# A change to a kernel

A Trainium2 kernel in Tile. Each change is traced through the code before it is run; then its result is given, and at the end why.

## The inputs

The reference program's inputs, by name, type and shape:

~~~text
x: float32 [6250, 128]
src: int32 [206250]
dst: int32 [206250]
edge_attr_128: float32 [206250, 128]
L0_gnn_W_w: float32 [128, 128]
L0_gnn_W_b: float32 [128]
L0_gnn_a_w: float32 [256, 1]
L0_gnn_a_b: float32 [1]
L1_gnn_ln_gamma: float32 [128]
L1_gnn_ln_beta: float32 [128]
L1_gnn_phi_w1: float32 [128, 128]
L1_gnn_phi_b1: float32 [128]
L1_gnn_phi_w2: float32 [128, 128]
L1_gnn_phi_b2: float32 [128]
L1_gnn_theta_w: float32 [128, 128]
L1_gnn_theta_b: float32 [128]
L2_gnn_Wl: float32 [128, 128]
L2_gnn_bl: float32 [128]
L2_gnn_Wr: float32 [128, 128]
L2_gnn_br: float32 [128]
L3_gnn_W: float32 [128, 128]
L3_gnn_att_src: float32 [1, 4, 32]
L3_gnn_att_dst: float32 [1, 4, 32]
L3_gnn_bias: float32 [128]
~~~

## The kernel

This version passes the check below. Parts that the changes do not touch are left out, as marked.

~~~python
from contextlib import ExitStack
import concourse.bass as bass
import concourse.tile as tile
from concourse import mybir
from concourse.bass import ds
from concourse.masks import make_identity
from concourse._compat import with_exitstack
F32 = mybir.dt.float32
I32 = mybir.dt.int32
BF16 = mybir.dt.bfloat16
AF = mybir.ActivationFunctionType
ALU = mybir.AluOpType
AX = mybir.AxisListType
N = 6250
D = 128
E = 206250
HEADS = 4
HD = D // HEADS
P = 128
NJ = 49
NP = P * NJ
NT = NP + P
TAIL = N - (NJ - 1) * P
J = 36
NG = -(-E // (P * J))
EP = NG * P * J
K = 4
KM = 12
CJ = 7
NC = NJ // CJ
DW = D + HEADS
EPS = 1e-5
NB = NJ + 1
W = 36
TE = EP // P
CH = -(-TE // P)
TP = CH * P
FAR = -1e30
@with_exitstack
def tile_gnn(ctx: ExitStack, tc: tile.TileContext, t: dict, out: bass.AP):
    nc = tc.nc
    x, src, dst, edge_attr = t["x"], t["src"], t["dst"], t["edge_attr_128"]
    consts = ctx.enter_context(tc.tile_pool(name="consts", bufs=1))
    keep = ctx.enter_context(tc.tile_pool(name="keep", bufs=1))
    dram = ctx.enter_context(tc.tile_pool(name="dram", bufs=1, space=bass.MemoryType.DRAM))
    X = keep.tile([P, NJ, D], F32, name="X")
    H = keep.tile([P, NJ, D], F32, name="H")
    asrc = keep.tile([P, NJ, HEADS], F32, name="asrc")
    adst = keep.tile([P, NJ, HEADS], F32, name="adst")
    amax = keep.tile([P, NJ, HEADS], F32, name="amax")
    nc.vector.memset(X[:, NJ - 1 :, :], 0.0)
    def node_rows(ap, j0, j1):
        return ap[j0 * P : j1 * P].rearrange("(j p) d -> p j d", p=P)
    nc.sync.dma_start(X[:, : NJ - 1, :], node_rows(x, 0, NJ - 1))
    nc.sync.dma_start(X[:TAIL, NJ - 1, :], x[(NJ - 1) * P :])
    top = consts.tile([P, 1], F32, name="top")
    nc.vector.memset(top, 3 * FAR)
    total = consts.tile([P, 1], F32, name="total")
    nc.vector.memset(total, 0.0)
    U = keep.tile([P, NJ, DW], F32, name="U")
    SLD = keep.tile([P, NJ, 2, NB], F32, name="SLD")
    ident = consts.tile([P, P], F32, name="ident")
    make_identity(nc, ident)
    ones = consts.tile([P, P], F32, name="ones")
    nc.vector.memset(ones, 1.0)
    eps = consts.tile([P, 1], F32, name="eps")
    nc.vector.memset(eps, EPS)
    before = consts.tile([P, P], F32, name="before")
    nc.gpsimd.affine_select(out=before, in_=ones, pattern=[[-1, P]], compare_op=ALU.is_gt,
                            fill=0.0, base=0, channel_multiplier=1)
    spare_i = consts.tile([P, 1], I32, name="spare_i")
    nc.gpsimd.iota(spare_i, pattern=[[0, 1]], base=NP, channel_multiplier=1)
    spare = consts.tile([P, 1], F32, name="spare")
    nc.vector.tensor_copy(spare, spare_i)
    node_i = consts.tile([P, NJ], I32, name="node_i")
    nc.gpsimd.iota(node_i, pattern=[[P, NJ]], base=0, channel_multiplier=1)
    pad = consts.tile([P, NJ], F32, name="pad")
    nc.vector.tensor_scalar(pad, node_i, float(N), FAR, op0=ALU.is_ge, op1=ALU.mult)
    def weight(name):
        w = consts.tile([D, D], F32, name="w_" + name)
        nc.scalar.dma_start(w, t[name])
        return w
    def row(ap, name, n=D):
        r = consts.tile([P, n], F32, name="r_" + name)
        nc.scalar.dma_start(r, bass.AP(tensor=ap.tensor, offset=ap.offset, ap=[[0, P], [1, n]]))
        return r
    w0 = weight("L0_gnn_W_w")
    b0 = row(t["L0_gnn_W_b"], "b0")
# ... lines 89 to 93 left out
    w1 = weight("L1_gnn_phi_w1")
    b1 = consts.tile([D, 1], F32, name="b1")
    nc.scalar.dma_start(b1, t["L1_gnn_phi_b1"].rearrange("(d o) -> d o", o=1))
    w2 = weight("L1_gnn_phi_w2")
    b2 = row(t["L1_gnn_phi_b2"], "b2")
# ... lines 99 to 106 left out
    w3 = consts.tile([D, D], F32, name="w3")
# ... lines 108 to 110 left out
    def tables(name, width, n):
        return [dram.tile([NT, width], F32, name=f"{name}{k}") for k in range(n)]
    t0h = dram.tile([NP, D], F32, name="t0h")
    t0p = dram.tile([NP, 1], F32, name="t0p")
    t0q = dram.tile([NP, 1], F32, name="t0q")
    t1x = dram.tile([NP, D], F32, name="t1x")
    t2x = dram.tile([NP, DW], F32, name="t2x")
    t3h = dram.tile([NP, DW], F32, name="t3h")
    t3a = dram.tile([NP, HEADS], F32, name="t3a")
    t3d = dram.tile([NP, 2 * HEADS], F32, name="t3d")
    sums = [tables("s0_", D, K), tables("s1_", D, K), tables("s2_", DW, K), tables("s3_", DW, K)]
    maxima = tables("m3_", HEADS, KM)
    edge_e = dram.tile([NG, P, J], F32, name="edge_e")
    to_src = dram.tile([NG, P, J], I32, name="to_src")
    to_dst = dram.tile([NG, P, J], I32, name="to_dst")
    zero = consts.tile([P, 10 * DW], F32, name="zero")
    nc.vector.memset(zero, 0.0)
    for layer in sums:
        for tab in layer:
# ... lines 130 to 133 left out
            )
    def of_group(ap, g):
        return ap[ds(g, 1)].rearrange("o p j -> (o p) j")
    src_g = src.rearrange("(g p j) -> g p j", p=P, j=J)
    dst_g = dst.rearrange("(g p j) -> g p j", p=P, j=J)
    attr_g = edge_attr.rearrange("(g p j) d -> g p (j d)", p=P, j=J)
    def chunk(ap, c):
        return node_rows(ap, c * CJ, (c + 1) * CJ)
    def cols(c):
        return slice(c * CJ, (c + 1) * CJ)
    def spread(col, w=D):
        return col[:, :, None].to_broadcast([P, CJ, w])
    def along(r, w=D):
        return r[:, None, :].to_broadcast([P, CJ, w])
    def centred(pool, v):
        mean = pool.tile([P, CJ], F32, name="mean")
        nc.vector.tensor_reduce(mean, v, AX.X, ALU.add)
        nc.vector.tensor_scalar_mul(mean, mean, 1.0 / D)
        d = pool.tile([P, CJ, D], F32, name="centred")
        nc.vector.tensor_sub(d, v, spread(mean))
        sq = pool.tile([P, CJ, D], F32, name="sq")
        nc.scalar.activation(sq, d, AF.Square)
        r = pool.tile([P, CJ], F32, name="rstd")
        nc.vector.tensor_reduce(r, sq, AX.X, ALU.add)
        nc.scalar.activation(r, r, AF.Sqrt, bias=eps, scale=1.0 / D)
        nc.vector.reciprocal(r, r)
        return d, r
    def norm_relu(pool, v, to):
        d, r = centred(pool, v)
        nc.vector.scalar_tensor_tensor(to, d, 0.0, spread(r), op0=ALU.max, op1=ALU.mult)
    def transposed(pool, psum, v, name):
        o = pool.tile([D, CJ, P], F32, name=name)
        for a in range(0, CJ, 4):
            n = min(4, CJ - a)
            ps = psum.tile([D, 4, P], F32, name="tr")
            for i in range(n):
                nc.tensor.transpose(ps[:, i, :], v[:, a + i, :], ident)
            nc.scalar.copy(o[:, a : a + n, :], ps[:, :n, :])
        return o
    def linear(psum, pairs, to, bias):
        for a in range(0, CJ, 4):
            n = min(4, CJ - a)
            ps = psum.tile([P, 4, D], F32, name="lin")
# ... lines 177 to 185 left out
    def summed(pool, layer, c, width):
        acc = pool.tile([P, CJ, width], F32, name="acc")
        nc.sync.dma_start(acc, chunk(layer[0], c))
        for k in range(1, len(layer)):
            part = pool.tile([P, CJ, width], F32, name="part", bufs=3)
            nc.sync.dma_start(part, chunk(layer[k], c))
            nc.vector.tensor_add(acc, acc, part)
        return acc
    def load_indices(pool, g, *which):
        got = []
        for i, ap in enumerate(which):
            v = pool.tile([P, J], I32, name=f"index{i}")
            nc.sync.dma_start(v, of_group(ap, g))
            got.append(v)
        return got
    def as_float(pool, v, name):
        f = pool.tile([P, J], F32, name=name)
        nc.vector.tensor_copy(f, v)
        return f
    def gather(to, table, idx, c):
        nc.gpsimd.indirect_dma_start(
            out=to, out_offset=None, in_=table,
            in_offset=bass.IndirectOffsetOnAxis(ap=idx[:, c : c + 1], axis=0))
    def scatter(table, idx, c, what, add=True):
        more = {"compute_op": ALU.add} if add else {}
        nc.gpsimd.indirect_dma_start(
            out=table, out_offset=bass.IndirectOffsetOnAxis(ap=idx[:, c : c + 1], axis=0),
            in_=what, in_offset=None, **more)
    def across(psum, idx_f, c0, n):
        ps = psum.tile([P, 4, P], F32, name="across")
        for i in range(n):
            nc.tensor.transpose(ps[:, i, :], idx_f[:, c0 + i : c0 + i + 1].to_broadcast([P, P]), ident)
        return ps
    def same(pool, psum, idx_f, c0, n, op=ALU.is_equal):
        ps = across(psum, idx_f, c0, n)
        s = pool.tile([P, 4, P], F32, name="same")
        nc.vector.tensor_tensor(s[:, :n, :], ps[:, :n, :],
                                idx_f[:, c0 : c0 + n, None].to_broadcast([P, n, P]), op)
        return s
    row1_i = consts.tile([P, P], I32, name="row1_i")
    nc.gpsimd.iota(row1_i, pattern=[[1, P]], base=1, channel_multiplier=0)
    row1 = consts.tile([P, P], BF16, name="row1")
    nc.vector.tensor_copy(row1, row1_i)
    flag = consts.tile([1, 1], I32, name="flag")
    with tc.tile_pool(name="s", bufs=1) as sc:
        def filled(name, shape, pattern, base=0, mult=0, dt=BF16):
            o = sc.tile(shape, dt, name=name)
            with tc.tile_pool(name="si", bufs=1) as short:
                v = short.tile(shape, I32, name="iota_i")
                nc.gpsimd.iota(v, pattern=pattern, base=base, channel_multiplier=mult)
                nc.vector.tensor_copy(o, v)
            return o
        of_block = filled("of_block", [P, NJ, W], [[1, NJ], [0, W]])
        of_slot = filled("of_slot", [P, P, W], [[1, P], [0, W]])
        block = filled("block", [P, NJ], [[1, NJ]], dt=F32)
        later = sc.tile([P, P], BF16, name="later")
# ... lines 242 to 244 left out
        up = sc.tile([P, 2 * W], BF16, name="up")
        nc.vector.memset(up[:, :W], 0.0)
        nc.vector.memset(up[:, W:], 1.0)
        own = sc.tile([NJ, NJ, W], BF16, name="own")
# ... lines 249 to 251 left out
        ones_b = sc.tile([P, P], BF16, name="ones_b")
        nc.vector.memset(ones_b, 1.0)
        tab = sc.tile([P, 4, TP], BF16, name="tab")
        t0 = sc.tile([P, NJ], F32, name="t0")
        t0_i = sc.tile([P, NJ], I32, name="t0_i")
        wrong = sc.tile([P, 1], F32, name="wrong")
        with tc.tile_pool(name="sl", bufs=1) as load, tc.tile_pool(
            name="slp", bufs=2, space=bass.MemoryType.PSUM
        ) as psum:
            full = (TE // P) * P
            rest = TE - full
            def tiles_of(name, ap, shift):
                v = load.tile([P, CH, P], I32, name=name)
# ... lines 265 to 272 left out
                f = load.tile([P, CH, P], F32, name=name + "_f")
# ... lines 274 to 280 left out
            last_i = load.tile([P, CH], I32, name="last_i")
            nc.vector.tensor_single_scalar(last_i, dst_v[:, :, P - 1], 7, op=ALU.logical_shift_right)
            last = load.tile([P, CH], F32, name="last")
            nc.vector.tensor_copy(last, last_i)
            pads = load.tile([P, CH], F32, name="pads")
            nc.vector.tensor_scalar(pads, dst_f[:, :, P - 1], float(N), 64.0, op0=ALU.is_ge, op1=ALU.mult)
            nc.vector.tensor_add(last, last, pads)
            less = load.tile([P, NJ, CH], F32, name="less")
            nc.vector.tensor_tensor(less, last[:, None, :].to_broadcast([P, NJ, CH]),
                                    block[:, :, None].to_broadcast([P, NJ, CH]), ALU.is_lt)
            n_less = load.tile([P, NJ], F32, name="n_less")
            nc.vector.tensor_reduce(n_less, less, AX.X, ALU.add)
            ps = psum.tile([P, NJ], F32, name="t0p")
# ... lines 294 to 296 left out
            val = load.tile([P, TP], I32, name="val")
            tmp = load.tile([P, TP], I32, name="tmp")
            for i, f in enumerate((src_f, dst_f)):
                for c in range(0, CH, 4):
                    n = min(4, CH - c)
                    pt = psum.tile([P, 4, P], F32, name="pt")
# ... lines 303 to 309 left out
                if i == 1:
                    far = load.tile([P, TP], BF16, name="far")
                    nc.vector.tensor_scalar(far, val, float(N), 64.0, op0=ALU.is_ge, op1=ALU.mult)
                    nc.vector.tensor_add(tab[:, 3, :], tab[:, 3, :], far)
        placed = sc.tile([P, NJ], F32, name="placed")
        with tc.tile_pool(name="sw", bufs=2) as pool, tc.tile_pool(
            name="sp", bufs=1, space=bass.MemoryType.PSUM
        ) as psum:
            for B in range(NJ):
                t = nc.values_load(t0_i[0:1, B : B + 1], engines=[mybir.EngineType.DVE],
                                   min_val=0, max_val=TP - W)
                win = pool.tile([P, 4, W], BF16, name="win")
                nc.vector.tensor_copy(win, tab[:, :, ds(t, W)])
                a = pool.tile([P, W], BF16, name="a")
                nc.vector.tensor_scalar(a, win[:, 3, :], float(B), 64.0, op0=ALU.not_equal, op1=ALU.mult)
                nc.vector.tensor_add(a, a, win[:, 2, :])
                q = pool.tile([P, NB, W], BF16, name="q")
                nc.vector.tensor_tensor(q[:, :NJ, :], of_block, a[:, None, :].to_broadcast([P, NJ, W]),
                                        ALU.is_equal)
                pc = psum.tile([NJ, W], F32, name="pc", bufs=2)
                for k in range(W):
                    nc.tensor.matmul(pc, q[:, :NJ, k], up[:, W - k : 2 * W - k], start=(k == 0), stop=(k == W - 1))
                cum = pool.tile([NJ, W], BF16, name="cum")
                nc.scalar.copy(cum, pc)
                cums = pool.tile([NJ, NJ, W], BF16, name="cums")
                nc.vector.tensor_mul(cums, own, cum[:, None, :].to_broadcast([NJ, NJ, W]))
                pick = pool.tile([P, NJ, W], BF16, name="pick")
                for b in range(0, NJ, 14):
                    n = min(14, NJ - b)
                    pr = psum.tile([P, 14, W], F32, name="pr", bufs=4)
# ... lines 340 to 342 left out
                rank = pool.tile([P, W], F32, name="rank")
# ... lines 344 to 347 left out
                slot = pool.tile([P, W], BF16, name="slot")
                nc.vector.scalar_tensor_tensor(slot, over, float(-P), rank, op0=ALU.mult, op1=ALU.add)
                f = pool.tile([P, 2, NB, W], BF16, name="f")
                for i in range(2):
                    nc.vector.tensor_mul(f[:, i], q, win[:, i, None, :].to_broadcast([P, NB, W]))
                at = pool.tile([P, P, W], BF16, name="at")
                nc.vector.tensor_tensor(at, of_slot, slot[:, None, :].to_broadcast([P, P, W]), ALU.is_equal)
                pf = psum.tile([P, 2, NB], F32, name="pf", bufs=2)
                for k in range(W):
                    nc.tensor.matmul(pf, at[:, :, k], f[:, :, :, k], start=(k == 0), stop=(k == W - 1))
                nc.scalar.copy(SLD[:, B], pf)
                has = pool.tile([P, NB], F32, name="has")
                nc.vector.tensor_single_scalar(has, SLD[:, B, 1, :], 0.0, op=ALU.is_gt)
                nc.vector.tensor_reduce(placed[:, B : B + 1], has, AX.X, ALU.add)
            both = sc.tile([P, 2], F32, name="both")
            nc.vector.tensor_reduce(both[:, 0:1], placed, AX.X, ALU.add)
            nc.vector.tensor_copy(both[:, 1:2], wrong)
            pa = psum.tile([P, 2], F32, name="pa", tag="pc", bufs=2)
# ... lines 366 to 370 left out
    def onehot(to, A, B, b, field):
        nc.vector.tensor_scalar(to, row1, SLD[:, B, field, b : b + 1], None, op0=ALU.is_equal)
    def bins_of(A):
        return [(B, A) for B in range(NJ)] + [(A, NJ)]
    def gather_mean(Y, to):
        with tc.tile_pool(name="gm1", bufs=1) as once, tc.tile_pool(name="gm", bufs=3) as pool, tc.tile_pool(
            name="gmp", bufs=3, space=bass.MemoryType.PSUM
        ) as psum:
            hi = once.tile([P, NJ, D + 1], BF16, name="hi")
            mid = once.tile([P, NJ, D], BF16, name="mid")
            lo = once.tile([P, NJ, D], BF16, name="lo")
            nc.vector.memset(hi[:, :, D:], 1.0)
            for c in range(NC):
                r = pool.tile([P, CJ, D], F32, name="r")
                nc.vector.tensor_copy(hi[:, cols(c), :D], Y[:, cols(c), :])
                nc.vector.tensor_sub(r, Y[:, cols(c), :], hi[:, cols(c), :D])
                nc.vector.tensor_copy(mid[:, cols(c), :], r)
                nc.vector.tensor_sub(r, r, mid[:, cols(c), :])
                nc.vector.tensor_copy(lo[:, cols(c), :], r)
            for A in range(NJ):
                pu = psum.tile([P, D + 1], F32, name="pu", bufs=2)
                bins = bins_of(A)
                for g in range(0, NB, 4):
                    some = bins[g : g + 4]
                    n = len(some)
                    so = pool.tile([P, 4, P], BF16, name="so")
                    do = pool.tile([P, 4, P], BF16, name="do")
                    pn = psum.tile([P, 4, P], F32, name="pn", bufs=4)
                    for i, (B, b) in enumerate(some):
                        nc.vector.tensor_scalar(so[:, i, :], row1, SLD[:, B, 0, b : b + 1], None, op0=ALU.is_equal)
                        nc.vector.tensor_scalar(do[:, i, :], row1, SLD[:, B, 1, b : b + 1], None, op0=ALU.is_equal)
                    for i in range(n):
                        nc.tensor.matmul(pn[:, i, :], do[:, i, :], so[:, i, :], start=True, stop=True)
                    many = pool.tile([P, 4, P], BF16, name="many")
                    nc.scalar.copy(many[:, :n, :], pn[:, :n, :])
                    for i, (B, b) in enumerate(some):
                        first, last = g + i == 0, g + i == NB - 1
                        nc.tensor.matmul(pu, many[:, i, :], hi[:, B, :], start=first, stop=False)
                        nc.tensor.matmul(pu[:, :D], many[:, i, :], mid[:, B, :], start=False, stop=False)
                        nc.tensor.matmul(pu[:, :D], many[:, i, :], lo[:, B, :], start=False, stop=last)
                nc.scalar.copy(to[:, A, : D + 1], pu)
    def layers(fast):
        with tc.tile_pool(name="n0", bufs=2) as pool, tc.tile_pool(
            name="n0p", bufs=2, space=bass.MemoryType.PSUM
        ) as psum:
            ps = psum.tile([D, D], F32, name="w3ps", bufs=1)
            nc.tensor.transpose(ps, w3r, ident)
            nc.scalar.copy(w3, ps)
            for c in range(NC):
                y = pool.tile([P, CJ, D], F32, name="y")
                norm_relu(pool, X[:, cols(c), :], y)
                yT = transposed(pool, psum, y, "yT")
                h = pool.tile([P, CJ, D], F32, name="h")
                linear(psum, [(yT, w0)], h, b0)
                nc.sync.dma_start(chunk(t0h, c), h)
                for r, table in ((a0s, t0p), (a0d, t0q)):
                    pr = pool.tile([P, CJ, D], F32, name="prod")
                    nc.vector.tensor_mul(pr, h, along(r))
                    v = pool.tile([P, CJ], F32, name="val")
# ... lines 430 to 435 left out
        with tc.tile_pool(name="e0", bufs=2) as pool, tc.tile_pool(
            name="e0p", bufs=4, space=bass.MemoryType.PSUM
        ) as psum:
            with tc.For_i(0, NG, 1) as g:
                si, di = load_indices(pool, g, src_g, dst_g)
                pe = pool.tile([P, J], F32, name="pe")
                qe = pool.tile([P, J], F32, name="qe")
# ... lines 443 to 445 left out
                for v, where, name in ((si, to_src, "s"), (di, to_dst, "d")):
                    f = as_float(pool, v, "f" + name)
                    count = pool.tile([P, J], F32, name="count" + name)
# ... lines 449 to 453 left out
                    move = pool.tile([P, J], F32, name="move" + name)
# ... lines 455 to 457 left out
                    to = pool.tile([P, J], I32, name="to" + name)
                    nc.vector.tensor_copy(to, move)
                    nc.sync.dma_start(of_group(where, g), to)
                e = pool.tile([P, J], F32, name="e")
# ... lines 462 to 464 left out
                m = pool.tile([P, 1], F32, name="m")
                nc.vector.tensor_reduce(m, e, AX.X, ALU.max)
                nc.vector.tensor_max(top, top, m)
        with tc.tile_pool(name="g0", bufs=1) as pool, tc.tile_pool(
            name="g0p", bufs=1, space=bass.MemoryType.PSUM
        ) as psum:
            ps = psum.tile([P, P], F32, name="topT")
# ... lines 472 to 474 left out
        with tc.tile_pool(name="f0", bufs=2) as pool, tc.tile_pool(
            name="f0p", bufs=3, space=bass.MemoryType.PSUM
        ) as psum:
            with tc.For_i(0, NG, 1) as g:
                si, di, to = load_indices(pool, g, src_g, dst_g, to_src)
                w = pool.tile([P, J], F32, name="w")
# ... lines 481 to 483 left out
                z = pool.tile([P, 1], F32, name="z")
                nc.vector.tensor_reduce(z, w, AX.X, ALU.add)
                nc.vector.tensor_add(total, total, z)
                for c in range(0, J, 4):
                    hd = pool.tile([P, 4, D], F32, name="hd", bufs=5)
# ... lines 489 to 491 left out
                    s = pool.tile([P, 4, P], F32, name="weighted")
# ... lines 493 to 495 left out
                    po = psum.tile([P, 4, D], F32, name="po")
                    for i in range(4):
                        nc.tensor.matmul(po[:, i, :], s[:, i, :], hd[:, i, :], start=True, stop=True)
                    o = pool.tile([P, 4, D], F32, name="o", bufs=3)
# ... lines 500 to 502 left out
        with tc.tile_pool(name="n1", bufs=2) as pool, tc.tile_pool(
            name="n1p", bufs=1, space=bass.MemoryType.PSUM
        ) as psum:
            ps = psum.tile([P, 1], F32, name="all")
            nc.tensor.matmul(ps, ones, total, start=True, stop=True)
            nc.vector.reciprocal(total, ps)
            for c in range(NC):
# ... lines 510 to 512 left out
                y = pool.tile([P, CJ, D], F32, name="y")
# ... lines 514 to 519 left out
                nc.sync.dma_start(chunk(t1x, c), n)
        with tc.tile_pool(name="e1", bufs=2) as pool, tc.tile_pool(
            name="e1p", bufs=1, space=bass.MemoryType.PSUM
        ) as psum:
            with tc.For_i(0, NG, 1) as g:
                si, di, to = load_indices(pool, g, src_g, dst_g, to_src)
                f = as_float(pool, si, "f")
                for c in range(0, J, 4):
                    ea = pool.tile([P, 4, D], F32, name="ea", bufs=4)
                    nc.sync.dma_start(ea, of_group(attr_g, g)[:, c * D : (c + 4) * D])
                    xs = pool.tile([P, 4, D], F32, name="xs", bufs=4)
                    xd = pool.tile([P, 4, D], F32, name="xd", bufs=5)
                    for i in range(4):
                        gather(xs[:, i, :], t1x, si, c + i)
                        gather(xd[:, i, :], t1x, di, c + i)
                    nc.vector.tensor_add(ea, ea, xs)
                    nc.vector.tensor_add(ea, ea, xd)
                    pT = psum.tile([D, 4, P], F32, name="pT", bufs=2)
                    for i in range(4):
                        nc.tensor.transpose(pT[:, i, :], ea[:, i, :], ident)
                    sT = pool.tile([D, 4, P], F32, name="sT")
                    nc.scalar.activation(sT, pT, AF.Silu)
                    ph = psum.tile([D, 4, P], F32, name="ph")
                    nc.tensor.matmul(ph, w1, sT, start=True, stop=True)
                    hT = pool.tile([D, 4, P], F32, name="hT")
                    nc.scalar.activation(hT, ph, AF.Silu, bias=b1)
                    pt = psum.tile([P, 4, D], F32, name="pt", bufs=2)
                    for i in range(4):
                        nc.tensor.matmul(pt[:, i, :], hT[:, i, :], w2, start=True, stop=True)
                    msg = pool.tile([P, 4, D], F32, name="msg")
                    nc.vector.tensor_add(msg, pt, b2[:, None, :].to_broadcast([P, 4, D]))
                    nc.vector.tensor_mul(msg, msg, xd)
                    s = same(pool, psum, f, c, 4)
                    po = psum.tile([P, 4, D], F32, name="po", bufs=2)
                    for i in range(4):
                        nc.tensor.matmul(po[:, i, :], s[:, i, :], msg[:, i, :], start=True, stop=True)
                    o = pool.tile([P, 4, D], F32, name="o", bufs=3)
                    nc.scalar.copy(o, po)
                    for i in range(4):
                        scatter(sums[1][(c + i) % K], to, c + i, o[:, i, :])
        with tc.tile_pool(name="n2", bufs=2) as pool, tc.tile_pool(
            name="n2p", bufs=2, space=bass.MemoryType.PSUM
        ) as psum:
            for c in range(NC):
                acc = summed(pool, sums[1], c, D)
# ... lines 565 to 567 left out
                o = pool.tile([P, CJ, D], F32, name="o")
# ... lines 569 to 573 left out
                if not fast:
                    yo = pool.tile([P, CJ, DW], F32, name="yo")
# ... lines 576 to 578 left out
        if fast:
            gather_mean(H, U)
        else:
            with tc.tile_pool(name="e2", bufs=2) as pool, tc.tile_pool(
                name="e2p", bufs=3, space=bass.MemoryType.PSUM
            ) as psum:
                with tc.For_i(0, NG, 1) as g:
                    si, di, to = load_indices(pool, g, src_g, dst_g, to_src)
                    f = as_float(pool, si, "f")
                    for c in range(0, J, 3):
                        xd = pool.tile([P, 3, DW], F32, name="xd", bufs=5)
# ... lines 590 to 592 left out
                        po = psum.tile([P, 3, DW], F32, name="po")
                        for i in range(3):
                            nc.tensor.matmul(po[:, i, :], s[:, i, :], xd[:, i, :], start=True, stop=True)
                        o = pool.tile([P, 3, DW], F32, name="o", bufs=3)
# ... lines 597 to 599 left out
        with tc.tile_pool(name="n3", bufs=2) as pool, tc.tile_pool(
            name="n3p", bufs=2, space=bass.MemoryType.PSUM
        ) as psum:
            for c in range(NC):
                acc = U[:, cols(c), :DW] if fast else summed(pool, sums[2], c, DW)
                deg = pool.tile([P, CJ], F32, name="deg")
                nc.vector.tensor_scalar_max(deg, acc[:, :, D], 1.0)
                nc.vector.reciprocal(deg, deg)
                mean = pool.tile([P, CJ, D], F32, name="agg")
# ... lines 609 to 611 left out
                o = pool.tile([P, CJ, D], F32, name="o")
                linear(psum, [(xT, wl), (mT, wr)], o, bl)
                nc.vector.tensor_scalar_max(o, o, 0.0)
                sq = pool.tile([P, CJ, D], F32, name="sq")
                nc.scalar.activation(sq, o, AF.Square)
                nr = pool.tile([P, CJ], F32, name="nr")
# ... lines 618 to 624 left out
                y = pool.tile([P, CJ, D], F32, name="y")
# ... lines 626 to 629 left out
                for r, to in ((att_s, asrc), (att_d, adst)):
                    pr = pool.tile([P, CJ, D], F32, name="prod")
# ... lines 632 to 634 left out
                ho = pool.tile([P, CJ, DW], F32, name="ho")
# ... lines 636 to 642 left out
        with tc.tile_pool(name="e3", bufs=2) as pool, tc.tile_pool(
            name="e3p", bufs=3, space=bass.MemoryType.PSUM
        ) as psum:
            with tc.For_i(0, NG, 1) as g:
                si, di, to = load_indices(pool, g, src_g, dst_g, to_dst)
                f = as_float(pool, di, "f")
                for c in range(0, J, 4):
                    av = pool.tile([P, 4, HEADS], F32, name="av", bufs=5)
                    cur = pool.tile([P, 4, HEADS], F32, name="cur", bufs=5)
# ... lines 652 to 656 left out
                    out_of = pool.tile([P, 4, P], F32, name="out_of")
# ... lines 658 to 660 left out
                    for i in range(4):
                        pa = psum.tile([P, HEADS, P], F32, name="pa")
                        for h in range(HEADS):
                            nc.tensor.transpose(pa[:, h, :], av[:, i, h : h + 1].to_broadcast([P, P]), ident)
                        b = pool.tile([P, HEADS, P], F32, name="b")
                        nc.vector.tensor_add(b, pa, out_of[:, i, None, :].to_broadcast([P, HEADS, P]))
                        m = pool.tile([P, HEADS], F32, name="m", bufs=4)
                        nc.vector.tensor_reduce(m, b, AX.X, ALU.max)
                        new = pool.tile([P, HEADS], F32, name="new", bufs=6)
                        nc.vector.tensor_max(new, m, cur[:, i, :])
                        scatter(maxima[(c + i) % KM], to, c + i, new, add=False)
        with tc.tile_pool(name="m3", bufs=3) as pool:
            def leaky(v):
                nc.vector.scalar_tensor_tensor(v, v, 0.2, v, op0=ALU.mult, op1=ALU.max)
            nc.vector.tensor_copy(amax, asrc)
            for tab in maxima:
                part = pool.tile([P, NJ, HEADS], F32, name="part")
# ... lines 678 to 681 left out
            both = pool.tile([P, NJ, 2 * HEADS], F32, name="both", bufs=1)
# ... lines 683 to 685 left out
        with tc.tile_pool(name="f3", bufs=2) as pool, tc.tile_pool(
            name="f3p", bufs=3, space=bass.MemoryType.PSUM
        ) as psum:
            with tc.For_i(0, NG, 1) as g:
                si, di, to = load_indices(pool, g, src_g, dst_g, to_dst)
                f = as_float(pool, di, "f")
                for c in range(0, J, 3):
                    hs = pool.tile([P, 3, DW], F32, name="hs", bufs=5)
                    ad = pool.tile([P, 3, 2 * HEADS], F32, name="ad", bufs=5)
# ... lines 695 to 697 left out
                    al = pool.tile([P, 3, HEADS], F32, name="al")
# ... lines 699 to 709 left out
                    po = psum.tile([P, 3, DW], F32, name="po")
                    for i in range(3):
                        nc.tensor.matmul(po[:, i, :], s[:, i, :], hs[:, i, :], start=True, stop=True)
                    o = pool.tile([P, 3, DW], F32, name="o", bufs=3)
# ... lines 714 to 716 left out
        with tc.tile_pool(name="n4", bufs=2) as pool:
            for c in range(NC):
                acc = summed(pool, sums[3], c, DW)
                al = pool.tile([P, CJ, HEADS], F32, name="al")
# ... lines 721 to 724 left out
                den = pool.tile([P, CJ, HEADS], F32, name="den")
                nc.vector.tensor_add(den, acc[:, :, D:], al)
                nc.vector.reciprocal(den, den)
                o = pool.tile([P, CJ, D], F32, name="o")
                def heads(v):
                    return v.rearrange("p j (h o) -> p j h o", h=HEADS)
                def per_head(v):
                    return v[:, :, :, None].to_broadcast([P, CJ, HEADS, HD])
# ... lines 733 to 745 left out
_INS = [
# ... lines 747 to 751 left out
def kernel(**inputs):
# ... lines 753 to 757 left out
    for name in _INS:
# ... lines 759 to 765 left out
        args[name] = nc.dram_tensor(f"in_{name}_dram", a.shape, mybir.dt.from_np(a.dtype),
                                    kind="ExternalInput").ap()
    out = nc.dram_tensor("out_0_dram", (N, D), F32, kind="ExternalOutput").ap()
# ... lines 769 to 773 left out
~~~

## The check

Each version is built for the chip and then run in the instruction-level simulator with its race detector on. The run must end, and the outputs must be finite and agree with the reference within bounds. A version can fail by a data race, a semaphore race, a deadlock, NaN or inf, wrong values, a read of memory that it has not written, or a refusal by the build. The simulator fills memory that was never written with NaN and refuses most reads of bytes that still belong to an earlier tile. Tile gives a tile its slot at its first write; tiles of one tag take their slots in the order in which the code first writes them, while other ready work may be reordered; a deadlock over slots is found when the kernel is built.

## Change 1, to the kernel above

~~~diff
--- before.py
+++ after.py
@@ -57,7 +57,7 @@
     nc.vector.memset(top, 3 * FAR)
     total = consts.tile([P, 1], F32, name="total")
     nc.vector.memset(total, 0.0)
-    U = keep.tile([P, NJ, DW], F32, name="U")
+    EID = keep.tile([P, NJ, NB], I32, name="EID")
     SLD = keep.tile([P, NJ, 2, NB], F32, name="SLD")
     ident = consts.tile([P, P], F32, name="ident")
     make_identity(nc, ident)
@@ -120,12 +120,14 @@
     t3d = dram.tile([NP, 2 * HEADS], F32, name="t3d")
     sums = [tables("s0_", D, K), tables("s1_", D, K), tables("s2_", DW, K), tables("s3_", DW, K)]
     maxima = tables("m3_", HEADS, KM)
+    sf = dram.tile([NP, DW], F32, name="sf")
+    rowA = dram.tile([NJ, 2, NB, P], BF16, name="rowA")
     edge_e = dram.tile([NG, P, J], F32, name="edge_e")
     to_src = dram.tile([NG, P, J], I32, name="to_src")
     to_dst = dram.tile([NG, P, J], I32, name="to_dst")
     zero = consts.tile([P, 10 * DW], F32, name="zero")
     nc.vector.memset(zero, 0.0)
-    for layer in sums:
+    def clear(layer):
         for tab in layer:
             w = tab.shape[1]
             nc.scalar.dma_start(
@@ -185,7 +187,7 @@
                                      bias[:, None, :].to_broadcast([P, n, D]))
     def summed(pool, layer, c, width):
         acc = pool.tile([P, CJ, width], F32, name="acc")
-        nc.sync.dma_start(acc, chunk(layer[0], c))
+        nc.sync.dma_start(acc, chunk(layer[0], c)[:, :, :width])
         for k in range(1, len(layer)):
             part = pool.tile([P, CJ, width], F32, name="part", bufs=3)
             nc.sync.dma_start(part, chunk(layer[k], c))
@@ -226,6 +228,12 @@
     nc.gpsimd.iota(row1_i, pattern=[[1, P]], base=1, channel_multiplier=0)
     row1 = consts.tile([P, P], BF16, name="row1")
     nc.vector.tensor_copy(row1, row1_i)
+    row1_f = consts.tile([P, P], F32, name="row1_f")
+    nc.vector.tensor_copy(row1_f, row1_i)
+    node1_i = consts.tile([P, 1], I32, name="node1_i")
+    nc.gpsimd.iota(node1_i, pattern=[[0, 1]], base=1, channel_multiplier=1)
+    node1 = consts.tile([P, 1], F32, name="node1")
+    nc.vector.tensor_copy(node1, node1_i)
     flag = consts.tile([1, 1], I32, name="flag")
     with tc.tile_pool(name="s", bufs=1) as sc:
         def filled(name, shape, pattern, base=0, mult=0, dt=BF16):
@@ -237,6 +245,11 @@
             return o
         of_block = filled("of_block", [P, NJ, W], [[1, NJ], [0, W]])
         of_slot = filled("of_slot", [P, P, W], [[1, P], [0, W]])
+        of_tile = filled("of_tile", [P, NB, W], [[0, NB], [1, W]], base=1)
+        edge = sc.tile([P, 1], F32, name="edge")
+        edge_i = sc.tile([P, 1], I32, name="edge_i")
+        nc.gpsimd.iota(edge_i, pattern=[[0, 1]], base=0, channel_multiplier=1)
+        nc.vector.tensor_copy(edge, edge_i)
         block = filled("block", [P, NJ], [[1, NJ]], dt=F32)
         later = sc.tile([P, P], BF16, name="later")
         nc.vector.memset(later, -1.0)
@@ -254,6 +267,7 @@
         tab = sc.tile([P, 4, TP], BF16, name="tab")
         t0 = sc.tile([P, NJ], F32, name="t0")
         t0_i = sc.tile([P, NJ], I32, name="t0_i")
+        base = sc.tile([P, NJ], F32, name="base")
         wrong = sc.tile([P, 1], F32, name="wrong")
         with tc.tile_pool(name="sl", bufs=1) as load, tc.tile_pool(
             name="slp", bufs=2, space=bass.MemoryType.PSUM
@@ -294,6 +308,7 @@
             nc.tensor.matmul(ps, ones, n_less, start=True, stop=True)
             nc.vector.tensor_scalar_min(t0, ps, float(TP - W))
             nc.vector.tensor_copy(t0_i, t0)
+            nc.vector.tensor_scalar(base, t0, 1.0, float(P), op0=ALU.subtract, op1=ALU.mult)
             val = load.tile([P, TP], I32, name="val")
             tmp = load.tile([P, TP], I32, name="tmp")
             for i, f in enumerate((src_f, dst_f)):
@@ -347,15 +362,29 @@
                 nc.vector.tensor_sub(q[:, B, :], q[:, B, :], over)
                 slot = pool.tile([P, W], BF16, name="slot")
                 nc.vector.scalar_tensor_tensor(slot, over, float(-P), rank, op0=ALU.mult, op1=ALU.add)
-                f = pool.tile([P, 2, NB, W], BF16, name="f")
+                f = pool.tile([P, 4, NB, W], BF16, name="f")
                 for i in range(2):
                     nc.vector.tensor_mul(f[:, i], q, win[:, i, None, :].to_broadcast([P, NB, W]))
+                nc.gpsimd.tensor_tensor(f[:, 2], q, of_tile, ALU.mult)
+                nc.scalar.activation(f[:, 3], q, AF.Copy, scale=edge)
                 at = pool.tile([P, P, W], BF16, name="at")
                 nc.vector.tensor_tensor(at, of_slot, slot[:, None, :].to_broadcast([P, P, W]), ALU.is_equal)
-                pf = psum.tile([P, 2, NB], F32, name="pf", bufs=2)
+                pf = psum.tile([P, 4, NB], F32, name="pf", bufs=1)
                 for k in range(W):
                     nc.tensor.matmul(pf, at[:, :, k], f[:, :, :, k], start=(k == 0), stop=(k == W - 1))
-                nc.scalar.copy(SLD[:, B], pf)
+                got = pool.tile([P, 4, NB], F32, name="got")
+                nc.scalar.copy(got, pf)
+                nc.vector.tensor_copy(SLD[:, B], got[:, :2])
+                e = pool.tile([P, NB], F32, name="e")
+                nc.vector.scalar_tensor_tensor(e, got[:, 2], float(P), got[:, 3], op0=ALU.mult, op1=ALU.add)
+                nc.vector.tensor_scalar(EID[:, B], e, base[:, B : B + 1], 0.0, op0=ALU.add, op1=ALU.max)
+                pg = psum.tile([2 * NB, P], F32, name="pg", bufs=1)
+                nc.tensor.transpose(pg, got[:, :2].rearrange("p f b -> p (f b)"), ident)
+                gr = pool.tile([2 * NB, P], BF16, name="gr")
+                nc.scalar.copy(gr, pg)
+                for i in range(2):
+                    nc.sync.dma_start(rowA[:, i, B, :], gr[i * NB : i * NB + NJ])
+                    nc.sync.dma_start(rowA[B, i, NJ : NJ + 1, :], gr[i * NB + NJ : (i + 1) * NB])
                 has = pool.tile([P, NB], F32, name="has")
                 nc.vector.tensor_single_scalar(has, SLD[:, B, 1, :], 0.0, op=ALU.is_gt)
                 nc.vector.tensor_reduce(placed[:, B : B + 1], has, AX.X, ALU.add)
@@ -368,25 +397,80 @@
             nc.vector.tensor_single_scalar(both[:, 1:2], pa[:, 1:2], 0.0, op=ALU.is_equal)
             nc.vector.tensor_mul(flag, both[0:1, 0:1], both[0:1, 1:2])
     good = nc.values_load(flag[0:1, 0:1], min_val=0, max_val=1)
-    def onehot(to, A, B, b, field):
-        nc.vector.tensor_scalar(to, row1, SLD[:, B, field, b : b + 1], None, op0=ALU.is_equal)
+    def parts(pool, Y, T):
+        for c in range(NC):
+            r = pool.tile([P, CJ, D], F32, name="r")
+            nc.vector.tensor_copy(T[:, 0, cols(c), :D], Y[:, cols(c), :])
+            nc.vector.tensor_sub(r, Y[:, cols(c), :], T[:, 0, cols(c), :D])
+            nc.vector.tensor_copy(T[:, 1, cols(c), :D], r)
+            nc.vector.tensor_sub(r, r, T[:, 1, cols(c), :D])
+            nc.vector.tensor_copy(T[:, 2, cols(c), :D], r)
+    def ends(pool, rows, b0, n, fields):
+        o = pool.tile([P, len(fields), n, P], BF16, name="ends", bufs=3)
+        for i, f in enumerate(fields):
+            r = rows[f, b0 : b0 + n, :]
+            nc.sync.dma_start(o[:, i], bass.AP(tensor=r.tensor, offset=r.offset, ap=[[0, P], [1, n * P]]))
+        nc.vector.tensor_scalar(o, o, node1, None, op0=ALU.is_equal)
+        return o
     def bins_of(A):
         return [(B, A) for B in range(NJ)] + [(A, NJ)]
+    def edge_mlp(Y, to):
+        with tc.tile_pool(name="em1", bufs=1) as once, tc.tile_pool(name="em", bufs=2) as pool, tc.tile_pool(
+            name="emp", bufs=2, space=bass.MemoryType.PSUM
+        ) as psum:
+            T = once.tile([P, 3, NJ, D], BF16, name="T")
+            with tc.tile_pool(name="em2", bufs=2) as short:
+                parts(short, Y, T)
+            for A in range(NJ):
+                pu = psum.tile([P, D], F32, name="pu", bufs=1)
+                bins = bins_of(A)
+                for g in range(0, NB, 4):
+                    some = bins[g : g + 4]
+                    n = len(some)
+                    ea = pool.tile([P, 4, D], F32, name="ea", bufs=6)
+                    for i, (B, b) in enumerate(some):
+                        gather(ea[:, i, :], edge_attr, EID[:, B], b)
+                    ob = ends(pool, rowA[A], g, n, (0, 1))
+                    pd = psum.tile([P, 4, D], F32, name="pd")
+                    for i, (B, b) in enumerate(some):
+                        for k in range(3):
+                            nc.tensor.matmul(pd[:, i, :], ob[:, 1, i, :], T[:, k, B, :], start=(k == 0), stop=(k == 2))
+                    xd = pool.tile([P, 4, D], F32, name="xd", bufs=3)
+                    nc.scalar.copy(xd[:, :n, :], pd[:, :n, :])
+                    nc.vector.tensor_add(ea[:, :n, :], ea[:, :n, :], xd[:, :n, :])
+                    pT = psum.tile([D, 4, P], F32, name="pT")
+                    for k in range(3):
+                        nc.tensor.matmul(pT[:, :n, :], T[:, k, A, :], ob[:, 0], start=(k == 0), stop=False)
+                    for i in range(n):
+                        nc.tensor.matmul(pT[:, i, :], ea[:, i, :], ident, start=False, stop=(i == n - 1))
+                    sT = pool.tile([D, 4, P], F32, name="sT")
+                    nc.scalar.activation(sT[:, :n, :], pT[:, :n, :], AF.Silu)
+                    ph = psum.tile([D, 4, P], F32, name="ph", bufs=1)
+                    nc.tensor.matmul(ph[:, :n, :], w1, sT[:, :n, :], start=True, stop=True)
+                    hT = pool.tile([D, 4, P], F32, name="hT")
+                    nc.scalar.activation(hT[:, :n, :], ph[:, :n, :], AF.Silu, bias=b1)
+                    pt = psum.tile([P, 4, D], F32, name="pt")
+                    for i in range(n):
+                        nc.tensor.matmul(pt[:, i, :], hT[:, i, :], w2, start=True, stop=True)
+                    msg = pool.tile([P, 4, D], F32, name="msg")
+                    nc.vector.tensor_add(msg[:, :n, :], pt[:, :n, :], b2[:, None, :].to_broadcast([P, n, D]))
+                    nc.vector.tensor_mul(msg[:, :n, :], msg[:, :n, :], xd[:, :n, :])
+                    s = pool.tile([P, 4, P], F32, name="at")
+                    for i, (B, b) in enumerate(some):
+                        nc.vector.tensor_scalar(s[:, i, :], row1_f, SLD[:, B, 0, b : b + 1], None, op0=ALU.is_equal)
+                    for i in range(n):
+                        nc.tensor.matmul(pu, s[:, i, :], msg[:, i, :], start=(g + i == 0), stop=(g + i == NB - 1))
+                o = pool.tile([P, D], F32, name="o")
+                nc.scalar.copy(o, pu)
+                nc.sync.dma_start(to[A * P : (A + 1) * P, :D], o)
     def gather_mean(Y, to):
         with tc.tile_pool(name="gm1", bufs=1) as once, tc.tile_pool(name="gm", bufs=3) as pool, tc.tile_pool(
             name="gmp", bufs=3, space=bass.MemoryType.PSUM
         ) as psum:
-            hi = once.tile([P, NJ, D + 1], BF16, name="hi")
-            mid = once.tile([P, NJ, D], BF16, name="mid")
-            lo = once.tile([P, NJ, D], BF16, name="lo")
-            nc.vector.memset(hi[:, :, D:], 1.0)
-            for c in range(NC):
-                r = pool.tile([P, CJ, D], F32, name="r")
-                nc.vector.tensor_copy(hi[:, cols(c), :D], Y[:, cols(c), :])
-                nc.vector.tensor_sub(r, Y[:, cols(c), :], hi[:, cols(c), :D])
-                nc.vector.tensor_copy(mid[:, cols(c), :], r)
-                nc.vector.tensor_sub(r, r, mid[:, cols(c), :])
-                nc.vector.tensor_copy(lo[:, cols(c), :], r)
+            T = once.tile([P, 3, NJ, D + 1], BF16, name="T")
+            nc.vector.memset(T[:, :, :, D:], 0.0)
+            nc.vector.memset(T[:, 0, :, D:], 1.0)
+            parts(pool, Y, T)
             for A in range(NJ):
                 pu = psum.tile([P, D + 1], F32, name="pu", bufs=2)
                 bins = bins_of(A)
@@ -405,11 +489,16 @@
                     nc.scalar.copy(many[:, :n, :], pn[:, :n, :])
                     for i, (B, b) in enumerate(some):
                         first, last = g + i == 0, g + i == NB - 1
-                        nc.tensor.matmul(pu, many[:, i, :], hi[:, B, :], start=first, stop=False)
-                        nc.tensor.matmul(pu[:, :D], many[:, i, :], mid[:, B, :], start=False, stop=False)
-                        nc.tensor.matmul(pu[:, :D], many[:, i, :], lo[:, B, :], start=False, stop=last)
-                nc.scalar.copy(to[:, A, : D + 1], pu)
+                        for k in range(3):
+                            nc.tensor.matmul(pu, many[:, i, :], T[:, k, B, :], start=first and k == 0,
+                                             stop=last and k == 2)
+                o = pool.tile([P, D + 1], F32, name="o")
+                nc.scalar.copy(o, pu)
+                nc.sync.dma_start(to[A * P : (A + 1) * P, : D + 1], o)
     def layers(fast):
+        for i, layer in enumerate(sums):
+            if not fast or i in (0, 3):
+                clear(layer)
         with tc.tile_pool(name="n0", bufs=2) as pool, tc.tile_pool(
             name="n0p", bufs=2, space=bass.MemoryType.PSUM
         ) as psum:
@@ -517,51 +606,55 @@
                 nc.vector.tensor_mul(d, d, spread(r))
                 nc.vector.tensor_mul(d, d, along(gamma))
                 nc.vector.tensor_add(n, d, along(beta))
-                nc.sync.dma_start(chunk(t1x, c), n)
-        with tc.tile_pool(name="e1", bufs=2) as pool, tc.tile_pool(
-            name="e1p", bufs=1, space=bass.MemoryType.PSUM
-        ) as psum:
-            with tc.For_i(0, NG, 1) as g:
-                si, di, to = load_indices(pool, g, src_g, dst_g, to_src)
-                f = as_float(pool, si, "f")
-                for c in range(0, J, 4):
-                    ea = pool.tile([P, 4, D], F32, name="ea", bufs=4)
-                    nc.sync.dma_start(ea, of_group(attr_g, g)[:, c * D : (c + 4) * D])
-                    xs = pool.tile([P, 4, D], F32, name="xs", bufs=4)
-                    xd = pool.tile([P, 4, D], F32, name="xd", bufs=5)
-                    for i in range(4):
-                        gather(xs[:, i, :], t1x, si, c + i)
-                        gather(xd[:, i, :], t1x, di, c + i)
-                    nc.vector.tensor_add(ea, ea, xs)
-                    nc.vector.tensor_add(ea, ea, xd)
-                    pT = psum.tile([D, 4, P], F32, name="pT", bufs=2)
-                    for i in range(4):
-                        nc.tensor.transpose(pT[:, i, :], ea[:, i, :], ident)
-                    sT = pool.tile([D, 4, P], F32, name="sT")
-                    nc.scalar.activation(sT, pT, AF.Silu)
-                    ph = psum.tile([D, 4, P], F32, name="ph")
-                    nc.tensor.matmul(ph, w1, sT, start=True, stop=True)
-                    hT = pool.tile([D, 4, P], F32, name="hT")
-                    nc.scalar.activation(hT, ph, AF.Silu, bias=b1)
-                    pt = psum.tile([P, 4, D], F32, name="pt", bufs=2)
-                    for i in range(4):
-                        nc.tensor.matmul(pt[:, i, :], hT[:, i, :], w2, start=True, stop=True)
-                    msg = pool.tile([P, 4, D], F32, name="msg")
-                    nc.vector.tensor_add(msg, pt, b2[:, None, :].to_broadcast([P, 4, D]))
-                    nc.vector.tensor_mul(msg, msg, xd)
-                    s = same(pool, psum, f, c, 4)
-                    po = psum.tile([P, 4, D], F32, name="po", bufs=2)
-                    for i in range(4):
-                        nc.tensor.matmul(po[:, i, :], s[:, i, :], msg[:, i, :], start=True, stop=True)
-                    o = pool.tile([P, 4, D], F32, name="o", bufs=3)
-                    nc.scalar.copy(o, po)
-                    for i in range(4):
-                        scatter(sums[1][(c + i) % K], to, c + i, o[:, i, :])
+                if not fast:
+                    nc.sync.dma_start(chunk(t1x, c), n)
+        if fast:
+            edge_mlp(H, sf)
+        else:
+            with tc.tile_pool(name="e1", bufs=2) as pool, tc.tile_pool(
+                name="e1p", bufs=1, space=bass.MemoryType.PSUM
+            ) as psum:
+                with tc.For_i(0, NG, 1) as g:
+                    si, di, to = load_indices(pool, g, src_g, dst_g, to_src)
+                    f = as_float(pool, si, "f")
+                    for c in range(0, J, 4):
+                        ea = pool.tile([P, 4, D], F32, name="ea", bufs=4)
+                        nc.sync.dma_start(ea, of_group(attr_g, g)[:, c * D : (c + 4) * D])
+                        xs = pool.tile([P, 4, D], F32, name="xs", bufs=4)
+                        xd = pool.tile([P, 4, D], F32, name="xd", bufs=5)
+                        for i in range(4):
+                            gather(xs[:, i, :], t1x, si, c + i)
+                            gather(xd[:, i, :], t1x, di, c + i)
+                        nc.vector.tensor_add(ea, ea, xs)
+                        nc.vector.tensor_add(ea, ea, xd)
+                        pT = psum.tile([D, 4, P], F32, name="pT", bufs=2)
+                        for i in range(4):
+                            nc.tensor.transpose(pT[:, i, :], ea[:, i, :], ident)
+                        sT = pool.tile([D, 4, P], F32, name="sT")
+                        nc.scalar.activation(sT, pT, AF.Silu)
+                        ph = psum.tile([D, 4, P], F32, name="ph")
+                        nc.tensor.matmul(ph, w1, sT, start=True, stop=True)
+                        hT = pool.tile([D, 4, P], F32, name="hT")
+                        nc.scalar.activation(hT, ph, AF.Silu, bias=b1)
+                        pt = psum.tile([P, 4, D], F32, name="pt", bufs=2)
+                        for i in range(4):
+                            nc.tensor.matmul(pt[:, i, :], hT[:, i, :], w2, start=True, stop=True)
+                        msg = pool.tile([P, 4, D], F32, name="msg")
+                        nc.vector.tensor_add(msg, pt, b2[:, None, :].to_broadcast([P, 4, D]))
+                        nc.vector.tensor_mul(msg, msg, xd)
+                        s = same(pool, psum, f, c, 4)
+                        po = psum.tile([P, 4, D], F32, name="po", bufs=2)
+                        for i in range(4):
+                            nc.tensor.matmul(po[:, i, :], s[:, i, :], msg[:, i, :], start=True, stop=True)
+                        o = pool.tile([P, 4, D], F32, name="o", bufs=3)
+                        nc.scalar.copy(o, po)
+                        for i in range(4):
+                            scatter(sums[1][(c + i) % K], to, c + i, o[:, i, :])
         with tc.tile_pool(name="n2", bufs=2) as pool, tc.tile_pool(
             name="n2p", bufs=2, space=bass.MemoryType.PSUM
         ) as psum:
             for c in range(NC):
-                acc = summed(pool, sums[1], c, D)
+                acc = summed(pool, [sf] if fast else sums[1], c, D)
                 nc.vector.tensor_add(acc, acc, H[:, cols(c), :])
                 nc.scalar.activation(acc, acc, AF.Silu)
                 aT = transposed(pool, psum, acc, "aT")
@@ -577,7 +670,7 @@
                     nc.vector.memset(yo[:, :, D:], 1.0)
                     nc.sync.dma_start(chunk(t2x, c), yo)
         if fast:
-            gather_mean(H, U)
+            gather_mean(H, sf)
         else:
             with tc.tile_pool(name="e2", bufs=2) as pool, tc.tile_pool(
                 name="e2p", bufs=3, space=bass.MemoryType.PSUM
@@ -601,7 +694,7 @@
             name="n3p", bufs=2, space=bass.MemoryType.PSUM
         ) as psum:
             for c in range(NC):
-                acc = U[:, cols(c), :DW] if fast else summed(pool, sums[2], c, DW)
+                acc = summed(pool, [sf] if fast else sums[2], c, DW)
                 deg = pool.tile([P, CJ], F32, name="deg")
                 nc.vector.tensor_scalar_max(deg, acc[:, :, D], 1.0)
                 nc.vector.reciprocal(deg, deg)
~~~

### Trace

1. Inventory, in diff order.
   - `U` leaves `keep`; `EID` [P,49,50] I32 enters. DRAM gains `sf` [NP,132] F32 and `rowA` [49,2,50,P] BF16. The clearing loop becomes `clear(layer)`.
   - `summed` slices its first load to `width`. New consts: `row1_f`, `node1_i`, `node1`.
   - Scratch pool `s` gains `of_tile`, `edge`, `edge_i`, `base`.
   - The bin loop widens `f` to four fields and `pf` to [P,4,50] with bufs=1. It adds `got`, `e`, `pg`, `gr`, the `EID` write and the `rowA` stores.
   - `parts`, `ends` and `edge_mlp` are new. `gather_mean` packs hi/mid/lo in `T` and stores to DRAM.
   - `layers` clears selected sums. The fast path replaces e1 by `edge_mlp(H, sf)`, and n2 and n3 read `sf`.

2. PSUM banks. In `sp`, `pc` takes 2, `pr` 4 (14*36*4 = 2016 bytes), `pf` 1 (200*4 = 800 bytes) and `pg` 1 (512 bytes), so 8. `pa` shares tag `pc`. In `emp`, `pu` 1, `pd` 2, `pT` 2, `ph` 1, `pt` 2 make 8. In `gmp`, 2+4 = 6. Exactly full twice, never over.

3. SBUF in the bin loop, bytes per partition.
   - `keep`: 25088*2 + 784*3 + 9800 + 19600 = 81928.
   - `s`: 3528+9216+3600+196+256+144+3528+256+13312, plus small tiles, is about 34300.
   - One `sw` buffer: 288+72+3600+72+3528+3528+144+72+14400+9216+800+200+256+200, about 36400; two make about 73000.
   - Sum about 189200 of about 208 KiB, leaving about 23600 for `consts`. Printed `consts` are `zero` 5280, five or so [P,P] tiles, and several weights and rows, about 11600. Hidden weight lines number at most 16, so about 8200 more at 512 each. It appears to fit. The exact total cannot be formed from printed lines.

4. Edge numbers. Is `EID` a legal row index?
   - `of_tile` runs 1..36 and `edge` 0..127. `base` is (t0-1)*128. A slot holding window tile 3, partition 5 gives (t0-1)*128 + 3*128 + 5, which is tile t0+2, lane 5. Correct.
   - For t0=0 and an empty slot, -128 is clamped by `op1=ALU.max` to 0. For a later empty slot the row is (t0-1)*128, inside the attribute rows when t0 counts real tiles (TE=1620).
   - Values 36 and 127 are exact in BF16, and sums below 2^24 are exact in F32.
   - `nc.gpsimd.tensor_tensor(f[:, 2], q, of_tile, ALU.mult)` has SBUF operands only. The Trainium skill's ScalarE page lets scale be a [128,1] pointer, which covers `scale=edge`.

5. `rowA`. Is every element written before `ends` reads it?
   - Trip B writes `rowA[:, i, B, :]` from rows i*50..i*50+48 of `gr`, then `rowA[B, i, NJ]` from row i*50+49. Over B=0..48, all 49*2*50 rows are covered.
   - `bins_of(A)` puts (B,A) at index B and (A,NJ) at 49, the same order.
   - Last group: g=48, n=2, flat count 2*128 contiguous within one field. Correct. Values to 128 are exact in BF16.
   - The stores and loads are DRAM-tile accesses that Tile orders. The hand-built `bass.AP(tensor=r.tensor, ...)` keeps the same tensor and offset.

6. `edge_mlp` arithmetic and the accumulation groups.
   - `pd[:, i]` completes k=0..2 before i+1 starts. A start clears bank bits but not data, and the finished columns are not added to again.
   - `pT` starts once over `[:, :n]`, k=1,2 add, then `ea` against `ident` adds per column with start=False. The bits stay set, so the sum is edge + dst + src, transposed.
   - `pu` lives in its own bank; start at g+i=0, stop at 49.
   - An empty slot has zero one-hots, so `xd` is 0, `msg` is 0 and the scatter matrix column is 0. Every partial tile is read only to n.

7. `H` as source. Does H hold what t1x held? n2 adds `H[:, cols(c), :]` where the layer input belongs. The lines that define `n` are left out; nothing printed contradicts it.

8. Clears. In the fast path sums 1 and 2 are untouched. Their slow-path users are in the else branches, and n2 and n3 substitute `[sf]`. Sums 0 and 3 are cleared before f0 and f3. No uncleared sum is read.

9. `sf` in its first life. `edge_mlp` writes `to[A * P : (A + 1) * P, :D]` for A=0..48, all 6272 rows, columns 0..127. n2 calls `summed(pool, [sf], c, D)` and reads columns 0..127 through the new slice. Closed by `[:, :, :width]`.

10. `sf` in its second life. `gather_mean` stores `to[A * P : (A + 1) * P, : D + 1]`, columns 0..128. n3 calls `summed(pool, [sf] if fast else sums[2], c, DW)` with DW = D + HEADS = 132.
    - For c=0 the load takes rows 0..895, columns 0..131. Columns 129, 130 and 131 are in the read.
    - Who writes them? `edge_mlp` stops at 127 and `gather_mean` at 128. `clear` runs only over `sums`, and `sf` is not in that list. No printed line writes `sf` elsewhere.
    - The same holds at c=3 and c=6: 896*3 elements each, 6272*3 in all.
    - Previously `acc = U[:, cols(c), :DW]` was only a view, and its consumers touched `acc[:, :, D]` and presumably the first D columns. Now a DMA really reads those bytes. The read is certain on the fast path on every schedule.

11. Do the unwritten columns reach a result? `deg` takes column 128, which is written. The line making `mean` is left out, but its tile is [P,CJ,D], so it needs only D columns. The likely harm is the read itself, not a wrong output.

12. Slots and `gather_mean`. `T[:, :, :, D:]` is zeroed, then the k=0 column is set to 1, so degree counts once over three full-width matmuls. `o` rotates through three slots. No tag waits on itself.

13. Weighing. Space, banks, indices, one-hots and groups close on printed lines. The remaining fault is the DW-wide load of `sf` in n3, three columns of which no instruction writes. The check counts a read of unwritten memory as a failure, and it happens on every fast run. A pass remains possible if copying unused bytes by DMA is tolerated. The forecast is a refusal on the read of never-written DRAM.

Verdict before the run: it reads memory that it has not written, or goes out of bounds (chance of passing: 36 in 100).

### Result

The version produced NaN or inf.

~~~text
NonfiniteError: sf_176 has 2688 nan elements, 2.272727272727273%
~~~

## Trying a fix

Step 10 found it. The message's 2688 is 896 rows times columns 129 to 131 of one `sf` chunk, and 3/132 is its 2.2727%. The repair must load only the 129 written columns on the fast path; the slow path, whose `part` loads are unsliced, keeps `DW`.

~~~diff
--- before.py
+++ after.py
@@ -695,5 +695,5 @@
         ) as psum:
             for c in range(NC):
-                acc = summed(pool, [sf] if fast else sums[2], c, DW)
+                acc = summed(pool, [sf] if fast else sums[2], c, D + 1 if fast else DW)
                 deg = pool.tile([P, CJ], F32, name="deg")
                 nc.vector.tensor_scalar_max(deg, acc[:, :, D], 1.0)
~~~

The fast load now takes columns 0 to 128, exactly those `gather_mean` stores for all 6272 rows. `summed` already slices its first load to `width`, and `deg` needs column 128. The tile `acc` shrinks, so space is no risk. The left-out line that fills `mean` likely reads only the first D columns. Reaching n3 suggests the bins, gathers and `edge_mlp` ran; wrong values or a later fault could still show. Chance of passing: 88 in 100.

The patched version passed the check.

The run confirms that no NaN reaches a load on the fast path and that the values agree; the patched version was not run on a chip. It cures the fault: the read is gone and no part of the change is given up. "The repair must load only the 129 written columns" is too strong: filling columns 129 to 131 of `sf` before n3 would serve too. The forecast guessed at the left-out `mean` line, as likely.

## Why change 1 failed

The rule is that every byte a DMA loads must have been written, whether or not a consumer uses it. It comes from the check, which fills unwritten memory with NaN, and from the message, whose 2688 is the NaN in the 896 rows of one loaded chunk of `sf`, not in the whole tensor. Before the change `U[:, cols(c), :DW]` was a view over the same width, with no load of its own. A chip would copy unused bytes and only the checker objects.

The trace in hindsight. Step 10 decided it, and step 11 rightly expected no wrong output. Step 13's "a refusal on the read of never-written DRAM" is right about the read, and only the kind of report differs from the verdict's: it is a nonfinite count on `sf`.

Step 3's "is about 34300" for `s` is false: the listed tiles make 34036, four [P,49] tiles add 784 and the one- and two-column tiles 20, so 34840; the fit stands.

Steps 3, 7 and 11 rested on left-out lines (`consts` size, `n`, `mean`). Step 13's claim that space closes "on printed lines" is therefore false: step 3 itself says that the exact total cannot be formed from them. The patched version settles that space suffices, that the values agree and that columns past 128 are not needed on the fast path. No second fault showed.

To carry over. When an on-chip view is replaced by a load from a fresh DRAM tile, compare the loaded width with the columns each producer stores; columns no consumer uses still count in this simulator.
